# Rotated inputs through three modulated attention and MLP layers

A Trainium2 kernel in raw Bass, and a series of changes to it. Each change is traced through the code, then its result is given.

After a rotation stage, `layers` runs L = 3 layers over B = 16 batch items, with every engine executing its own prologue, `half_step` calls and epilogue, so that the MLP of one step overlaps the attention of the next. Each layer's weights arrive as NP = 15 pieces through SLOTS = 3 staging slots, loaded by GpSimd DMAs, and are split into a float32r high part and a low remainder. The vector engine converts w_in (pieces 0 to 2) and w_down (11 to 14) and counts them on `s_v_high` and `s_v_low`; the scalar engine makes the high parts of w_out and w_up (3 to 10) and GpSimd their low parts, counted on `s_w_high` and `s_w_low`. Explicit semaphore counts order the engines, and `converted(n, l)` turns a piece and a layer into the count to wait for.

## The inputs

The reference program's inputs, by name, type and shape:

~~~text
x: float32 [16, 256, 288]
cond_1152: float32 [16, 288]
L0_cond_P: float32 [288, 64]
L0_cond_W: float32 [2016, 288]
L0_cond_b: float32 [2016]
L1_cond_W_qkv: float32 [288, 864]
L1_cond_b_qkv: float32 [864]
L1_cond_W_proj: float32 [288, 288]
L1_cond_b_proj: float32 [288]
L1_cond_W_fc1: float32 [288, 1152]
L1_cond_b_fc1: float32 [1152]
L1_cond_W_fc2: float32 [1152, 288]
L1_cond_b_fc2: float32 [288]
L1_cond_W_ada: float32 [288, 1728]
L1_cond_b_ada: float32 [1728]
L2_cond_qkv_w: float32 [288, 864]
L2_cond_qkv_b: float32 [864]
L2_cond_out_w: float32 [288, 288]
L2_cond_out_b: float32 [288]
L2_cond_w1: float32 [288, 1152]
L2_cond_b1: float32 [1152]
L2_cond_w2: float32 [1152, 288]
L2_cond_b2: float32 [288]
L2_cond_ada_w: float32 [288, 1728]
L2_cond_ada_b: float32 [1728]
L3_cond_w_qkv: float32 [288, 864]
L3_cond_b_qkv: float32 [864]
L3_cond_w_proj: float32 [288, 288]
L3_cond_b_proj: float32 [288]
L3_cond_w_fc1: float32 [288, 1152]
L3_cond_b_fc1: float32 [1152]
L3_cond_w_fc2: float32 [1152, 288]
L3_cond_b_fc2: float32 [288]
L3_cond_w_ada: float32 [288, 1728]
L3_cond_b_ada: float32 [1728]
~~~

## The kernel

This version passes the check below. Parts that the changes do not touch are left out, as marked.

~~~python
from contextlib import ExitStack
import concourse.bass as bass
from concourse import mybir
F32 = mybir.dt.float32
F32R = mybir.dt.float32r
ALU = mybir.AluOpType
ACT = mybir.ActivationFunctionType
AX = mybir.AxisListType
P = 128
B, T, C = 16, 256, 288
R = 64
L = 3
H = 16
HD = C // H
KC, NCH = 96, 3
FF = 4 * C
NPAIR = B // 2
SQUARINGS = 8
EPS = 1e-6
MOD_KINDS = (0, 3, 1, 4)
STACK = KC + 2
STACK_LOW = slice(R, KC + 1)
MOD_WIDTH = 2 * P + KC
GATE_START = 4 * MOD_WIDTH
ADA = GATE_START + 2 * C
NG = H // 4
NF = FF // P
QK_ROWS, QK_TILES = 7 * HD, 5
PAIR = 2 * HD
V_START = QK_ROWS * QK_TILES
IN_COLS = V_START + C
QK_USES, UP_USES = 3, 5
PAIR_ROWS, SHIFTED_ROWS = 6 * HD, 6 * HD + 2
SCALE = float(HD) ** -0.5
def rotation_setup(nc, dram, keep):
    mods, u_twice, g_rot = keep["mods"], keep["u_twice"], keep["g_rot"]
    ident = keep["ident"]
    with ExitStack() as ctx:
        def sb(name, shape, dt=F32):
            return ctx.enter_context(nc.sbuf_tensor(name, shape, dt))
        def sem(name):
            return ctx.enter_context(nc.semaphore(name))
# ... lines 43 to 74 left out
        qr_ps = ctx.enter_context(nc.psum_tensor("qr_ps", [P, 2, 512], F32))
        ps_a = ctx.enter_context(nc.psum_tensor("ps_a", [P, 2, 512], F32))
        ps_b = ctx.enter_context(nc.psum_tensor("ps_b", [P, 2, 512], F32))
        ada_ps = ctx.enter_context(nc.psum_tensor("ada_ps", [P, 2, 512], F32))
# ... lines 79 to 115 left out
        EARLY, PER_ROUND = R - 6 * SQUARINGS, 6
        SQUARED = ((0,), (1, 2), (3,), (4,), (5, 6), (7,))
# ... lines 118 to 289 left out
        def _(dve):
            V = nc.vector
# ... lines 292 to 383 left out
            def blocks(ps):
                return ps[:, :, :].rearrange("p h (n c) -> p (h n) c", c=P)
            def scaled_sum(out, in0, scalar, in1, op=ALU.add):
                return V.scalar_tensor_tensor(out=out[:, :, :], in0=in0, scalar=scalar, in1=in1, op0=ALU.mult, op1=op)
# ... lines 388 to 431 left out
def apply_rotation(nc, dram, keep):
    ident, u_twice, g_rot = keep["ident"], keep["u_twice"], keep["g_rot"]
    with ExitStack() as ctx:
        def sb(name, shape, dt=F32):
            return ctx.enter_context(nc.sbuf_tensor(name, shape, dt))
        def sem(name):
            return ctx.enter_context(nc.semaphore(name))
        AHEAD = 4
# ... lines 440 to 444 left out
        xt_ps = [ctx.enter_context(nc.psum_tensor(f"xt_ps{i}", [P, 2, 512], F32)) for i in range(2)]
        z_ps = ctx.enter_context(nc.psum_tensor("z_ps", [P, 2, 512], F32))
        d_ps = ctx.enter_context(nc.psum_tensor("d_ps", [P, 2, 512], F32))
# ... lines 448 to 458 left out
        PRE_D, PRE_OUT, PRE_Z = 2, 2, 1
# ... lines 460 to 465 left out
        def follows(m, k, n):
            return not isinstance(m, int) or AHEAD * m + k + n < B
# ... lines 468 to 559 left out
def layers(nc, dram, keep):
    dram["sum_scratch"] = nc.dram_tensor("sum_scratch", (4, 2 * 512), F32, kind="Internal").ap()
    ident, mods = keep["ident"], keep["mods"]
    with ExitStack() as ctx:
        def sb(name, shape, dt=F32):
            return ctx.enter_context(nc.sbuf_tensor(name, shape, dt))
        def sem(name):
            return ctx.enter_context(nc.semaphore(name))
        SLOTS = 3
# ... lines 569 to 605 left out
        scores = [ctx.enter_context(nc.psum_tensor(f"scores{i}", [P, 2, 2, T], F32)) for i in range(2)]
        pv_ps = ctx.enter_context(nc.psum_tensor("pv_ps", [P, 512], F32))
        mlp2_ps = ctx.enter_context(nc.psum_tensor("mlp2_ps", [P, 512], F32))
        att_ps = ctx.enter_context(nc.psum_tensor("att_ps", [P, 512], F32))
        mlp_ps = ctx.enter_context(nc.psum_tensor("mlp_ps", [P, 512], F32))
# ... lines 611 to 675 left out
        PIECES_A, PIECES_B = 16 * 9, 16 * 15
        PRE_EXP, PRE_PV, G_PRE, PRE2, PRE = 2, 2, 2, 2, 1
        TRS = 2
        def qk_rows_of(m):
            return QK_ROWS if m < 2 else 3 * PAIR
        def piece(name, high, low, low_rows, view, rows, cols):
            return dict(name=name, high=high, low=low, low_rows=low_rows, view=view, rows=rows, cols=cols)
# ... lines 683 to 699 left out
        NP = len(pieces)
        OF = {name: range(a, b) for name, a, b in (("w_in", 0, 3), ("w_out", 3, 5), ("w_up", 5, 11), ("w_down", 11, 15))}
        BY_VECTOR = [*OF["w_in"], *OF["w_down"]]
        BY_OTHERS = [*OF["w_out"], *OF["w_up"]]
        def converted(n, l):
            made = BY_VECTOR if n in BY_VECTOR else BY_OTHERS
            return len(made) * l + made.index(n) + 1
# ... lines 707 to 719 left out
        def conversion(n, rows):
            p = pieces[n]
            if p["name"] != "w_in":
                return [(p["high"][rows], p["low"][rows], staged(n)[rows])]
            return list(zip(qkv_order(p["high"][rows], False), qkv_order(p["low"][rows], False),
                            qkv_order(staged(n)[rows], True)))
# ... lines 726 to 741 left out
        def neighbours(l, b):
            start = isinstance(l, int) and isinstance(b, int) and l == 0 and b == 0
            final = isinstance(l, int) and isinstance(b, int) and l == L - 1
            return not start, not (final and b >= B - 1), not (final and b >= B - 2)
        def at(b, n):
            return isinstance(b, int) and b == n
        @block.sync
        def _(sp):
# ... lines 750 to 764 left out
            def head_into_stack(j, par, part, src, row, units, signal, key=True):
                dest = slice(PAIR * j + HD * par, PAIR * j + HD * par + HD)
                stack = k_stack[dest, units, par, :] if key else q_stack[dest, units, :]
                sp.dma_start(stack.bitcast(F32), qk[part][row:row + HD, src, :].bitcast(F32)).then_inc(signal, 16)
            Q_PARTS, K_PARTS = (0, 1, 0), (0, 0, 1)
            def stacks(it, first=False):
                hold(s_qk_lo, 3 * it + 3)
                if not first:
# ... lines 773 to 779 left out
                for j in range(3):
                    into_stack(j, Q_PARTS[j], slice(0, 2), slice(2 * PAIR, 3 * PAIR), slice(5, 7), s_stack_b)
                    for par in range(2):
                        head_into_stack(j, par, Q_PARTS[j], slice(par, par + 1), 3 * PAIR, slice(7, 8), s_stack_b, key=False)
                for j in range(3):
                    for par in range(2):
# ... lines 786 to 792 left out
            def store(it, b):
                hold(s_x_out, 2 * it + 2 + PRE2)
                sp.dma_start(dram["out"][b], x_out[:, :, :]).then_inc(s_x_st, 16)
            def gate(it, tile, which, signal, free, count):
                hold(free, count)
                row = gate_rows[bass.ds(it, 1), which * C:(which + 1) * C]
                sp.dma_start(tile[:, :], row.rearrange("a c -> (a c)").partition_broadcast(P)).then_inc(signal, 16)
            def prologue():
                load_x_in(1, 1)
                sp.wait_ge(s_kinit, 5)
                stacks(0, first=True)
                negated_maxima(0)
            def half_step(l, b):
                it = l * B + b
                before, after, after_next = neighbours(l, b)
                hold(s_x_one, 2 * it + PRE)
                sp.dma_start(x_mid[:, :, :], dram["out"][b]).then_inc(s_xmid, 16)
                gate(it, gate_a, 0, s_gate_a, s_proj_gated, 2 * it + PRE)
                if after_next:
                    load_x_in(it + 2, (b + 2) % B if isinstance(b, int) else b + 2)
                if after:
                    stacks(it + 1)
# ... lines 815 to 817 left out
                if before:
                    store(it - 1, (b - 1) % B if isinstance(b, int) else b - 1)
            def epilogue():
                store(L * B - 1, B - 1)
# ... lines 822 to 824 left out
        def _(pool):
            tt = nc.gpsimd.tensor_tensor
            nc.gpsimd.memset(minus_half[:, :], -0.5).then_inc(s_half, 1)
            for sm in (s_x_one, s_o_lo, s_hlo_m):
                pool.sem_inc(sm, PRE)
            pool.sem_inc(s_x_out, PRE2)
            pool.sem_inc(s_g_lo, G_PRE)
            pool.wait_ge(s_half, 1)
            def inverse_deviation(order, it):
                pool.wait_ge(s_var[order], 2 * it + 2)
                pool.sem_inc(s_tick[1], 1)
                nc.gpsimd.tensor_scalar(rstd[:, 0, :], mean_var[:, :, 1], EPS, None, ALU.add).then_inc(s_pow[order], 1)
                pool.wait_ge(s_pow[order], it + 1)
                tt(rstd[:, 1, :], rstd[:, 0, :], minus_half[:, :], ALU.pow).then_inc(s_rstd[order], 1)
            def low(out, full, high, signal):
                tt(out, full, high.bitcast(F32), ALU.subtract).then_inc(signal, 1)
            def stage(l, n):
                src = dram[pieces[n]["name"]][bass.ds(l, 1)]
                if pieces[n]["name"] == "b_down":
                    src = src.rearrange("l p c -> (l p) c")
                else:
                    src = src.rearrange("l p a c -> (l p) a c")[pieces[n]["view"]]
                pool.dma_start(staged(n), src).then_inc(s_stage[n % SLOTS], 16)
            def low_weights(name, l, which=None, last_layer=False):
                for n in OF[name] if which is None else [OF[name][k] for k in which]:
                    p = pieces[n]
                    rows = p["low_rows"]
                    pool.wait_ge(s_w_high, converted(n, l))
                    for high, low_part, full in conversion(n, rows):
                        last = tt(low_part, full, high.bitcast(F32), ALU.subtract)
                    last.then_inc(s_w_low, 1)
                    follower = (l, n + SLOTS) if n + SLOTS < NP else (l + 1, n % SLOTS)
                    pool.wait_ge(s_w_low, converted(n, l))
                    if n + SLOTS < NP or not last_layer:
                        stage(*follower)
            def stage_behind(l, which, last_layer=False):
                for n in which:
                    pool.wait_ge(s_v_low, converted(n, l))
                    if n + SLOTS < NP:
                        stage(l, n + SLOTS)
                    elif not last_layer:
                        stage(l + 1, n % SLOTS)
            def attention_low(it):
                pool.wait_ge(s_hhi_a, 3 * it + 2)
                low(h_att[1][:, :, :], h_full[:, 0:2, :], h_att[0][:, 0:2, :], s_hlo_a)
            def prologue():
                for n in range(SLOTS):
                    stage(0, n)
                inverse_deviation(0, 0)
                nc.gpsimd.memset(v_sb[:, :, :, :], 1.0).then_inc(s_init, 1)
                nc.gpsimd.memset(k_stack[:, :, :, :].bitcast(F32), 0.0).then_inc(s_kinit, 1)
                stage_behind(0, OF["w_in"])
                attention_low(0)
                inverse_deviation(0, 1)
                low_weights("w_out", 0)
                attention_low(1)
            def half_step(l, b):
                it = l * B + b
                before, after, after_next = neighbours(l, b)
                if before:
                    add_attention(it - 1)
                    inverse_deviation(1, it - 1)
                if at(b, 0) and before:
                    low_weights("w_out", l)
                if at(b, 1):
                    low_weights("w_up", l, (0, 1, 2))
                if before:
                    mlp_low(it - 1)
                if after_next:
                    inverse_deviation(0, it + 2)
                if at(b, 1):
                    low_weights("w_up", l, (3, 4, 5))
                    stage_behind(l, OF["w_down"][0:1])
                if before:
                    for n in range(UP_USES):
                        hidden_low(it - 1, n)
                if at(b, 1):
                    stage_behind(l, OF["w_down"][1:4], last_layer=isinstance(l, int) and l == L - 1)
                for half in range(2):
                    pool.wait_ge(s_o, 2 * it + half + 1)
                    tt(o_full[:, half, :], o_full[:, half, :], inv_sum[:, half, :], ALU.mult).then_inc(s_o_norm, 1)
                for half in range(2):
                    pool.wait_ge(s_o_norm, 2 * it + half + 1)
                    low(o_att[1][:, half, :], o_full[:, half, :], o_att[0][:, half, :], s_o_lo)
                if after_next:
                    attention_low(it + 2)
                if at(b, B - 2) and after_next:
                    stage_behind(l + 1, OF["w_in"])
                if before:
                    add_mlp(it - 1)
            def add_attention(it):
                pool.wait_ge(s_xmid, 16 * it + 16)
                for t in range(2):
                    pool.wait_ge(s_proj_gated, 2 * it + t + 1 + PRE)
                    tt(x_one[:, t, :], x_mid[:, t, :], gated[:, t, :], ALU.add).then_inc(s_x_one, 1)
            def mlp_low(it):
                pool.wait_ge(s_hhi_m, 3 * it + 2)
                low(h_mlp[1][:, :, :], h_full[:, 0:2, :], h_mlp[0][:, 0:2, :], s_hlo_m)
            def hidden_low(it, n):
                tiles = slice(2 * n, min(2 * n + 2, NF))
                width = (tiles.stop - tiles.start) * T
                pool.wait_ge(s_gelu, 2 * (UP_USES * it + n + 1))
                low(hidden[1][:, tiles, :].rearrange("p a t -> p (a t)"), g_full[:, n % 2, 0:width],
                    hidden[0][:, tiles, :].rearrange("p a t -> p (a t)"), s_g_lo)
            def add_mlp(it):
                for t in range(2):
                    pool.wait_ge(s_down_gated, 2 * it + t + 1 + PRE2)
                    if t == 0:
                        pool.wait_ge(s_x_st, 16 * it + 16 * B)
                    tt(x_out[:, t, :], x_one[:, t, :], gated[:, t, :], ALU.add).then_inc(s_x_out, 1)
            def epilogue():
                it = L * B - 1
                add_attention(it)
                inverse_deviation(1, it)
                mlp_low(it)
                for n in range(UP_USES):
                    hidden_low(it, n)
                add_mlp(it)
            whole_run(pool, prologue, half_step, epilogue)
        @block.scalar
        def _(act):
# ... lines 946 to 950 left out
            evict = nc.scalar.activation
            def high_weights(name, l, which=None):
                for n in OF[name] if which is None else [OF[name][k] for k in which]:
                    act.wait_ge(s_stage[n % SLOTS], 16 * (l * (NP // SLOTS) + n // SLOTS + 1))
                    for high, _, full in conversion(n, slice(0, pieces[n]["rows"])):
                        last = evict(high, full, ACT.Copy)
                    last.then_inc(s_w_high, 1)
            def attention_modulate(it, chunks, a_before, m_before):
                if 0 in chunks:
                    if a_before is not None:
                        act.wait_ge(s_hlo_a, a_before)
                        act.wait_ge(s_hhi_a, 3 * a_before)
                    if m_before is not None:
                        act.wait_ge(s_hlo_m, m_before + PRE)
                        act.wait_ge(s_hhi_m, 3 * m_before)
                for c in chunks:
                    act.wait_ge(s_tr_a, TRS * it + c // 2 + 1)
                    rows = P if c < 2 else KC
                    bank = att_ps if c < 2 else pv_ps
                    evict(h_full[0:rows, c, :], bank[0:rows, (c % 2) * T:(c % 2 + 1) * T], ACT.Identity,
                          scale=mods[0:rows, 2, c, bass.ds(it, 1)], bias=mods[0:rows, 0, c, bass.ds(it, 1)])\
                        .then_inc(s_h_a, 1)
            def qk_high(it, n):
                act.wait_ge(s_qk_ps, QK_USES * it + n + 1)
                if n == 0:
                    act.wait_ge(s_stack_a, PIECES_A * it + 16)
                    act.wait_ge(s_stack_b, PIECES_B * it + 16)
                tiles = slice(2 * n, min(2 * n + 2, QK_TILES))
                rows = qk_rows_of(2 * n)
                width = (tiles.stop - tiles.start) * T
                evict(qk[0][0:rows, tiles, :].rearrange("p a t -> p (a t)"), qk_bank[n][0:rows, 0:width], ACT.Copy)\
                    .then_inc(s_qk_hi, 1)
            def v_evict(it, kt):
                act.wait_ge(s_v_ps, 2 * it + kt + 1 + PRE)
                if kt == 0:
                    act.wait_ge(s_pv, NG * it + PRE_PV)
                evict(v_sb[:, kt, :, 0:HD], att_ps[:, 0:C].rearrange("p (h d) -> p h d", d=HD), ACT.Copy)\
                    .then_inc(s_v, 1)
# ... lines 989 to 992 left out
            def exponentials(it, u):
                act.wait_ge(s_st, 8 * it + u + 1 + PRE)
                products = max((u - 4) // 2 + 1, 0)
                act.wait_ge(s_pv, NG * it + products + PRE_PV)
                evict(probs[:, u % 4, :, :, :], scores[u % 2][:, :, :, :], ACT.Exp, scale=SCALE)\
                    .then_inc(s_exp, 1)
            def copy_o(it, half):
                act.wait_ge(s_pv, NG * it + 2 * half + 2 + PRE_PV)
                act.wait_ge(s_o_lo, 2 * it + PRE)
                evict(o_full[:, half, :], pv_ps[:, :], ACT.Copy).then_inc(s_o_full, 1)
            def load_table(function):
                evict(warm[:, :], ident[:, 0:1], function)
            def gather_sums(it):
                act.wait_ge(s_o_full, 2 * it + 2 + PRE)
                act.dma_start(dram["sum_scratch"], o_full[HD:P:32, :, :].rearrange("i h t -> i (h t)"))\
                   .then_inc(s_sum_st, 16)
# ... lines 1009 to 1011 left out
            def store_inverse(it):
                act.wait_ge(s_inv, it + 1)
                act.dma_start(dram["inv_scratch"].rearrange("i (j e) -> (i j) e", e=32), inv_few[:, :])\
                  .then_inc(s_inv_st, 16)
            def spread_inverse(it, parts):
                act.wait_ge(s_inv_st, 16 * it + 16)
                for i in parts:
                    act.dma_start(inv_sum[32 * i:32 * i + 32, :, :].rearrange("d h t -> d (h t)"),
                                  dram["inv_scratch"][i].partition_broadcast(32)).then_inc(s_inv_ld, 16)
            def gelu(it, n):
                act.wait_ge(s_up, UP_USES * it + n + 1 + PRE)
                act.wait_ge(s_g_lo, UP_USES * it + max(n - 1, 0) + G_PRE)
                if n == 0:
                    act.wait_ge(s_down, 2 * it + PRE)
                tiles = slice(2 * n, min(2 * n + 2, NF))
                width = (tiles.stop - tiles.start) * T
                bank = up_bank[n % 2]
                evict(g_full[:, n % 2, 0:width], bank[:, 0:width], ACT.Gelu_apprx_tanh).then_inc(s_gelu, 1)
                evict(hidden[0][:, tiles, :].rearrange("p a t -> p (a t)"), bank[:, 0:width], ACT.Gelu_apprx_tanh)\
                    .then_inc(s_gelu, 1)
            def prologue():
                attention_modulate(0, (0, 1, 2), None, None)
                for n in range(QK_USES):
                    qk_high(0, n)
                act.wait_ge(s_init, 5)
                act.wait_ge(s_kinit, 5)
                for kt in range(2):
                    v_evict(0, kt)
                attention_modulate(1, (0, 1, 2), 1, None)
                high_weights("w_out", 0)
            def half_step(l, b):
                it = l * B + b
                before, after, after_next = neighbours(l, b)
                negate_maxima(it)
                for n in range(3):
                    if after:
                        qk_high(it + 1, n)
                    if n < 2:
                        if at(b, 1):
                            high_weights("w_up", l, (n + 1,))
                        exponentials(it, n)
                for u in range(2, 5):
                    exponentials(it, u)
                    if at(b, 0) and before and u == 3:
                        act.wait_ge(s_proj, 2 * it + PRE)
                        high_weights("w_out", l)
                exponentials(it, 5)
                copy_o(it, 0)
                if at(b, 1):
                    high_weights("w_up", l, (3,))
                exponentials(it, 6)
                if at(b, 1):
                    high_weights("w_up", l, (4,))
                exponentials(it, 7)
                copy_o(it, 1)
                gather_sums(it)
                if at(b, 1):
                    high_weights("w_up", l, (5,))
                if after:
                    v_evict(it + 1, 0)
                if before:
                    load_table(ACT.Gelu_apprx_tanh)
                    gelu(it - 1, 0)
                load_sums(it)
                if after:
                    v_evict(it + 1, 1)
                if before:
                    for n in range(1, UP_USES):
                        gelu(it - 1, n)
                        if n == 2:
                            store_inverse(it)
                        if n == 3:
                            spread_inverse(it, (0, 1))
                    spread_inverse(it, (2, 3))
                    load_table(ACT.Exp)
                else:
                    store_inverse(it)
                    spread_inverse(it, range(4))
                if after_next:
                    attention_modulate(it + 2, (0, 1, 2), None if before else it + 2, it if before else None)
                if at(b, 0):
                    high_weights("w_up", l, (0,))
            def epilogue():
                it = L * B - 1
                for n in range(UP_USES):
                    gelu(it, n)
            whole_run(act, prologue, half_step, epilogue)
        @block.tensor
        def _(pe):
            mm = nc.tensor.matmul
            pe.sem_inc(s_st, PRE)
            pe.sem_inc(s_down, PRE)
            pe.sem_inc(s_pv, PRE_PV)
            for sm in (s_v_ps, s_up, s_max_ps, s_proj):
# ... lines 1106 to 1108 left out
            def split(out, high, low_part, weights, steps, start=True, stop=True):
                n, total = 0, 3 * len(steps)
                for s in steps:
                    a, c = s
                    for left, w in ((high, 0), (high, 1), (low_part, 0)):
                        last = mm(out, a(left), c(weights[w]), start=start and n == 0, stop=stop and n == total - 1)
                        n += 1
                return last
# ... lines 1117 to 1121 left out
            def transposes(it, bank, chunks, done):
                for c in chunks:
                    for t in range(2):
                        width = P if c < 2 else KC
                        last = nc.tensor.transpose(bank[0:width, (c % 2) * T + t * P:(c % 2) * T + (t + 1) * P],
                                                   x_hat[:, t, c * P:c * P + width], ident[:, :])
                last.then_inc(done, 1)
            def attention_transposes(it, v_before=True):
                pe.wait_ge(s_xhat_a, 4 * it + 4)
                if v_before:
                    pe.wait_ge(s_v, 2 * it + PRE)
                    pe.wait_ge(s_o_full, 2 * it - 2 + PRE)
                transposes(it, att_ps, (0, 1), s_tr_a)
                transposes(it, pv_ps, (2,), s_tr_a)
            def mlp_transposes(it, qk_between):
                pe.wait_ge(s_xhat_m, 4 * it + 4)
                if qk_between:
                    pe.wait_ge(s_qk_lo, QK_USES * (it + 2) + 2)
                else:
                    pe.wait_ge(s_proj_gated, 2 * it + 2 + PRE)
                transposes(it, mlp_ps, (0, 1), s_tr_m)
                transposes(it, mlp2_ps, (2,), s_tr_m)
            def qk_tiles(it, n, m_between=True):
                if n == 0:
                    pe.wait_ge(s_hlo_a, it + 1)
                    pe.wait_ge(s_hhi_a, 3 * it + 3)
                    pe.wait_ge(s_neg, it + PRE)
                    pe.wait_ge(s_h_a, NCH * it + NCH)
                elif n == 1:
                    if m_between:
                        pe.wait_ge(s_proj_gated, 2 * it - 3 + PRE)
                    elif it > 0:
                        pe.wait_ge(s_qk_lo, QK_USES * it)
                else:
                    pe.wait_ge(s_qk_lo, QK_USES * it + 1)
                for m in range(2 * n, min(2 * n + 2, QK_TILES)):
                    cols = slice(m * QK_ROWS, m * QK_ROWS + qk_rows_of(m))
                    for count, (w, h) in enumerate(channel_steps(w_in, h_att)):
                        last = mm(qk_bank[n][0:cols.stop - cols.start, (m % 2) * T:(m % 2 + 1) * T], w[:, cols], h,
                                  start=count == 0, stop=count == 6)
                last.then_inc(s_qk_ps, 1)
            def values(it, kt):
                if kt == 0:
                    pe.wait_ge(s_qk_lo, QK_USES * it + QK_USES)
                else:
                    pe.wait_ge(s_v, 2 * it + 1 + PRE)
                for count, (w, h) in enumerate(channel_steps(w_in, h_att)):
                    last = mm(att_ps[:, 0:C], h[:, kt * P:(kt + 1) * P], w[:, V_START:IN_COLS],
                              start=count == 0, stop=count == 6)
                last.then_inc(s_v_ps, 1)
            def score_unit(it, u):
                if u == 0:
                    pe.wait_ge(s_stack_a, PIECES_A * (it + 1) + 16)
                if u == 5:
                    pe.wait_ge(s_stack_b, PIECES_B * (it + 1) + 16)
                if u < 2:
                    pe.wait_ge(s_exp, 8 * it - 1 + u + PRE_EXP)
                else:
                    pe.wait_ge(s_max, 8 * it + u - 1)
                r = slice(0, PAIR_ROWS)
                for par in range(2):
                    for qt in range(2):
                        last = mm(scores[u % 2][:, par, qt, :], q_stack[r, u, qt * P:(qt + 1) * P],
                                  k_stack[r, u, par, :], start=True, stop=True)
                last.then_inc(s_score, 1)
            def maxima_transposes(it, after):
                pe.wait_ge(s_max, 8 * it + 8)
                pe.wait_ge(s_h_a, NCH * (it + 2 if after else it + 1))
                pe.wait_ge(s_v, 2 * it + 2 + PRE)
                for qt in range(2):
# ... lines 1192 to 1223 left out
            def up(it, n):
                if n == 0:
                    pe.wait_ge(s_hlo_m, it + 1 + PRE)
                    pe.wait_ge(s_hhi_m, 3 * it + 3)
                    pe.wait_ge(s_h_m, NCH * it + NCH)
                elif n == 1:
                    pe.wait_ge(s_proj_gated, 2 * it + 2 + PRE)
                else:
                    pe.wait_ge(s_gelu, 2 * (UP_USES * it + n - 1))
                for m in range(2 * n, min(2 * n + 2, NF)):
                    for count, (w, h) in enumerate(channel_steps(w_up, h_mlp)):
                        last = mm(up_bank[n % 2][:, (m % 2) * T:(m % 2 + 1) * T], w[:, m * P:(m + 1) * P], h,
                                  start=count == 0, stop=count == 6)
                last.then_inc(s_up, 1)
            def down(it, t, part):
                if part == 0:
                    if t == 0:
                        pe.wait_ge(s_gelu, 2 * (UP_USES * it + UP_USES))
                    mm(token_bank[t][:, 0:C], ones[:, :], b_down[:, :], start=True, stop=False)
                tiles = range(3 * part, 3 * part + 3)
                pe.wait_ge(s_g_lo, UP_USES * it + tiles[-1] // 2 + 1 + G_PRE)
                last = split(token_bank[t][:, 0:C], hidden[0], hidden[1], w_down,
                             [(lambda h, m=m: h[:, m, t * P:(t + 1) * P], lambda w, m=m: w[:, m, :]) for m in tiles],
                             start=False, stop=part == 2)
                if part == 2:
                    last.then_inc(s_down, 1)
            def weights_ready(name, l):
                n = OF[name].stop - 1
                pe.wait_ge(s_v_low if n in BY_VECTOR else s_w_low, converted(n, l))
            def prologue():
                attention_transposes(0, v_before=False)
                weights_ready("w_in", 0)
                for n in range(QK_USES):
                    qk_tiles(0, n, m_between=False)
                values(0, 0)
                values(0, 1)
                attention_transposes(1)
                for u in range(8):
                    score_unit(0, u)
            def half_step(l, b):
                it = l * B + b
                before, after, after_next = neighbours(l, b)
                if before:
                    if at(b, 1):
                        weights_ready("w_out", l)
                    projection(it - 1, 0)
                maxima_transposes(it, after)
                if before:
                    projection(it - 1, 1)
                if after and at(b, B - 1):
                    weights_ready("w_in", l + 1)
                for n in range(3):
                    if after:
# ... lines 1277 to 1288 left out
                shifted_unit(it, 7)
                weighted_values(it, 2)
                weighted_values(it, 3)
                m = it - 1
                if before:
                    if at(b, 1):
                        pe.wait_ge(s_w_low, converted(OF["w_up"][2], l))
                    up(m, 0)
                if after:
                    values(it + 1, 1)
                if before:
                    for n in range(1, UP_USES):
                        if at(b, 1) and n == 2:
                            weights_ready("w_up", l)
                        up(m, n)
                if after:
                    score_unit(it + 1, 0)
                    score_unit(it + 1, 1)
                if after_next:
                    attention_transposes(it + 2)
                if at(b, 1):
                    weights_ready("w_down", l)
                for n in range(6):
                    if before:
# ... lines 1313 to 1315 left out
            def epilogue():
                it = L * B - 1
                projection(it, 0)
                projection(it, 1)
                mlp_transposes(it, False)
                for n in range(UP_USES):
                    up(it, n)
                for t in range(2):
                    for part in range(3):
                        down(it, t, part)
            whole_run(pe, prologue, half_step, epilogue)
        @block.vector
        def _(dve):
# ... lines 1329 to 1344 left out
            def x_hats(order, it, x_tile, done):
                dve.wait_ge(s_var[order], 2 * it + 2)
                dve.wait_ge(s_rstd[order], it + 1)
                for t in range(2):
                    for out, part in ((x_hat[:, t, 0:C], x_tile[:, t, :]),
                                      (x_hat[:, t, C:MOD_WIDTH].rearrange("p (n c) -> p n c", n=2),
                                       x_tile[:, t, 2 * P:C].unsqueeze(1).to_broadcast([P, 2, C - 2 * P]))):
                        nc.vector.tensor_scalar(out, part, mean_var[:, t, 0:1], rstd[:, 1, t:t + 1],
                                                ALU.subtract, ALU.mult).then_inc(done, 1)
            def attention_norm(it):
                def ready(t):
                    if t == 0:
                        dve.wait_ge(s_xin, 16 * it + 16)
                norm(0, it, x_in, ready, s_xhat_a)
# ... lines 1359 to 1365 left out
            def attention_high(it):
                dve.wait_ge(s_h_a, NCH * it + NCH)
                dve.wait_ge(s_v_ps, 2 * it + PRE)
                high(h_att[0], it, s_hhi_a)
            def qk_low(it, n):
                dve.wait_ge(s_qk_hi, QK_USES * it + n + 1)
                tiles = slice(2 * n, min(2 * n + 2, QK_TILES))
                rows = qk_rows_of(2 * n)
                width = (tiles.stop - tiles.start) * T
                tt(qk[1][0:rows, tiles, :].rearrange("p a t -> p (a t)"), qk_bank[n][0:rows, 0:width],
                   qk[0][0:rows, tiles, :].rearrange("p a t -> p (a t)").bitcast(F32), ALU.subtract)\
                    .then_inc(s_qk_lo, 1)
            def convert_weights(l, which):
                for n in which:
                    dve.wait_ge(s_stage[n % SLOTS], 16 * (l * (NP // SLOTS) + n // SLOTS + 1))
                    for high, _, full in conversion(n, slice(0, pieces[n]["rows"])):
                        last = nc.vector.tensor_copy(high, full)
                    last.then_inc(s_v_high, 1)
                for n in which:
                    dve.wait_ge(s_v_high, converted(n, l))
                    for high, low_part, full in conversion(n, pieces[n]["low_rows"]):
                        last = tt(low_part, full, high.bitcast(F32), ALU.subtract)
                    last.then_inc(s_v_low, 1)
            def unit_max(it, u):
                dve.wait_ge(s_score, 8 * it + u + 1)
                if u == 0:
                    dve.wait_ge(s_max_ps, it + PRE)
                nc.vector.tensor_reduce(out=maxima[:, :, :, u].rearrange("p q r -> p r q"), in_=scores[u % 2][:, :, :, :],
                                        axis=AX.X, op=ALU.max).then_inc(s_max, 1)
            def inverse(it):
                dve.wait_ge(s_sum, 16 * it + 16)
                nc.vector.reciprocal(inv_few[:, :], sums[:, :]).then_inc(s_inv, 1)
            def normalise(it):
                dve.wait_ge(s_inv_ld, 64 * it + 64)
                dve.wait_ge(s_proj, 2 * it + PRE)
                for half in range(2):
                    tt(o_att[0][:, half, :], o_full[:, half, :], inv_sum[:, half, :], ALU.mult).then_inc(s_o, 1)
# ... lines 1403 to 1410 left out
            def mlp_modulate(it, h_before):
                dve.wait_ge(s_hlo_a, h_before)
                for c in range(NCH):
                    dve.wait_ge(s_tr_m, TRS * it + c // 2 + 1 + PRE)
                    rows = P if c < 2 else KC
                    dve.sem_inc(s_tick[2], 1)
                    bank = mlp_ps if c < 2 else mlp2_ps
                    nc.vector.tensor_scalar(h_full[0:rows, c, :], bank[0:rows, (c % 2) * T:(c % 2 + 1) * T],
                                            mods[0:rows, 3, c, bass.ds(it, 1)], mods[0:rows, 1, c, bass.ds(it, 1)],
# ... lines 1420 to 1424 left out
            def gate_down(it, t):
                if t == 0:
                    dve.wait_ge(s_gate_f, 16 * it + 16)
                dve.wait_ge(s_down, 2 * it + t + 1 + PRE)
                tt(gated[:, t, :], token_bank[t][:, 0:C], gate_f[:, :], ALU.mult).then_inc(s_down_gated, 1)
            def prologue():
                attention_norm(0)
                x_hats(0, 0, x_in, s_xhat_a)
                convert_weights(0, OF["w_in"])
                attention_high(0)
                dve.wait_ge(s_init, 5)
                dve.wait_ge(s_kinit, 1)
                last_rows = slice(P - 32, P)
                ones_rows = v_sb[last_rows].rearrange("p k h d -> p (k h d)").rearrange("p (u t) -> p u t", t=T)
                for par in range(2):
                    for u in (0, 4):
                        nc.vector.tensor_scalar(k_stack[last_rows, u:u + 4, par, :], ones_rows,
                                                ident[last_rows, PAIR_ROWS + par:PAIR_ROWS + par + 1], None,
                                                ALU.mult).then_inc(s_kinit, 1)
                for n in range(QK_USES):
                    qk_low(0, n)
                attention_norm(1)
                dve.wait_ge(s_tr_a, TRS)
                x_hats(0, 1, x_in, s_xhat_a)
                attention_high(1)
                for u in range(8):
                    unit_max(0, u)
            def half_step(l, b):
                it = l * B + b
                before, after, after_next = neighbours(l, b)
                if before:
                    gate_projection(it - 1)
# ... lines 1457 to 1459 left out
                if before:
                    dve.wait_ge(s_tr_a, TRS * (it + 2 if after else it + 1))
                    x_hats(1, it - 1, x_one, s_xhat_m)
                if after:
                    qk_low(it + 1, 1)
                    qk_low(it + 1, 2)
                if before:
                    mlp_modulate(it - 1, it + 2 if after else it + 1)
                    mlp_high(it - 1)
                if after_next:
                    attention_norm(it + 2)
                if after_next:
                    dve.wait_ge(s_tr_a, TRS * (it + 2))
                    dve.wait_ge(s_tr_m, TRS * it + PRE)
                    x_hats(0, it + 2, x_in, s_xhat_a)
                if at(b, 1):
                    convert_weights(l, OF["w_down"][0:3])
                inverse(it)
                if at(b, 1):
                    convert_weights(l, OF["w_down"][3:4])
                if at(b, B - 2) and after_next:
                    dve.wait_ge(s_v_ps, 2 * it + 4 + PRE)
                    convert_weights(l + 1, OF["w_in"])
                for u in range(8):
                    if u == 3:
                        normalise(it)
                    if u == 6 and after_next:
                        attention_high(it + 2)
                    if u == 6 and before:
                        gate_down(it - 1, 0)
                    if after:
# ... lines 1491 to 1493 left out
            def epilogue():
                it = L * B - 1
                gate_projection(it)
                mlp_norm(it)
                dve.wait_ge(s_tr_a, TRS * (it + 1))
                x_hats(1, it, x_one, s_xhat_m)
                mlp_modulate(it, it + 1)
                mlp_high(it)
                gate_down(it, 0)
                gate_down(it, 1)
# ... lines 1504 to 1529 left out
_LAYERS = [
# ... lines 1531 to 1540 left out
def _layout(np, inputs):
# ... lines 1542 to 1552 left out
    return {
# ... lines 1554 to 1558 left out
        "w_ada": pick("ada", _modulation),
        "w_in": pick("qkv", _stacked),
        "w_out": pick("out", _by_head),
        "w_up": pick("up", _stacked),
        "w_down": np.stack([a[w["down"][0]].reshape(NF, P, C).transpose(1, 0, 2) for w in _LAYERS]),
        "b_down": b_down,
        "ident": np.eye(P, dtype=f),
# ... lines 1566 to 1568 left out
def build(nc, dram):
    dram["v_scratch"] = nc.dram_tensor("v_scratch", (B, R * R), F32, kind="Internal").ap()
    dram["gate_scratch"] = nc.dram_tensor("gate_scratch", (L, B, 2 * C), F32, kind="Internal").ap()
    dram["qk_scratch"] = nc.dram_tensor("qk_scratch", (2, 2, H // 2, 2, HD, T), F32, kind="Internal").ap()
    dram["inv_scratch"] = nc.dram_tensor("inv_scratch", (4, 2 * 512), F32, kind="Internal").ap()
    with ExitStack() as ctx:
        def sb(name, shape):
            return ctx.enter_context(nc.sbuf_tensor(name, shape, F32))
        keep = {"ident": sb("ident", [P, P]), "mods": sb("mods", [P, 4, 3, L * B])}
        with ExitStack() as inner:
            for name, shape in (("u_twice", [KC, NCH, P]), ("g_rot", [P, NPAIR, C])):
                keep[name] = inner.enter_context(nc.sbuf_tensor(name, shape, F32))
# ... lines 1581 to 1583 left out
def kernel(**inputs):
# ... lines 1585 to 1590 left out
    for name, a in _layout(_np, inputs).items():
        arrays[f"in_{name}"] = _np.ascontiguousarray(a)
        dram[name] = nc.dram_tensor(f"in_{name}", a.shape, _mybir.dt.from_np(a.dtype), kind="ExternalInput").ap()
    dram["out"] = nc.dram_tensor("out_x", (B, P, 2, C), F32, kind="ExternalOutput").ap()
# ... lines 1595 to 1599 left out
~~~

## The check

Each version is built for the chip and then run in the instruction-level simulator with its race detector on. The run must end, and the outputs must be finite and agree with the reference within bounds. A version can fail by a data race (a PSUM bank conflict among them), a semaphore race, a deadlock, NaN or inf, wrong values, a read of memory that it has not written, or a refusal by the build. The simulator fills memory that was never written with NaN and refuses most reads of bytes that still belong to an earlier tile.

## Change 1, to the kernel above

~~~diff
--- before.py
+++ after.py
@@ -857,8 +857,8 @@
                     pool.wait_ge(s_w_low, converted(n, l))
                     if n + SLOTS < NP or not last_layer:
                         stage(*follower)
-            def stage_behind(l, which, last_layer=False):
-                for n in which:
+            def stage_behind(name, l, last_layer=False):
+                for n in OF[name]:
                     pool.wait_ge(s_v_low, converted(n, l))
                     if n + SLOTS < NP:
                         stage(l, n + SLOTS)
@@ -873,7 +873,7 @@
                 inverse_deviation(0, 0)
                 nc.gpsimd.memset(v_sb[:, :, :, :], 1.0).then_inc(s_init, 1)
                 nc.gpsimd.memset(k_stack[:, :, :, :].bitcast(F32), 0.0).then_inc(s_kinit, 1)
-                stage_behind(0, OF["w_in"])
+                stage_behind("w_in", 0)
                 attention_low(0)
                 inverse_deviation(0, 1)
                 low_weights("w_out", 0)
@@ -894,12 +894,11 @@
                     inverse_deviation(0, it + 2)
                 if at(b, 1):
                     low_weights("w_up", l, (3, 4, 5))
-                    stage_behind(l, OF["w_down"][0:1])
                 if before:
                     for n in range(UP_USES):
                         hidden_low(it - 1, n)
                 if at(b, 1):
-                    stage_behind(l, OF["w_down"][1:4], last_layer=isinstance(l, int) and l == L - 1)
+                    stage_behind("w_down", l, last_layer=isinstance(l, int) and l == L - 1)
                 for half in range(2):
                     pool.wait_ge(s_o, 2 * it + half + 1)
                     tt(o_full[:, half, :], o_full[:, half, :], inv_sum[:, half, :], ALU.mult).then_inc(s_o_norm, 1)
@@ -909,7 +908,7 @@
                 if after_next:
                     attention_low(it + 2)
                 if at(b, B - 2) and after_next:
-                    stage_behind(l + 1, OF["w_in"])
+                    stage_behind("w_in", l + 1)
                 if before:
                     add_mlp(it - 1)
             def add_attention(it):
@@ -1055,18 +1054,14 @@
                     if at(b, 0) and before and u == 3:
                         act.wait_ge(s_proj, 2 * it + PRE)
                         high_weights("w_out", l)
+                    if at(b, 1):
+                        high_weights("w_up", l, (u + 1,))
                 exponentials(it, 5)
                 copy_o(it, 0)
-                if at(b, 1):
-                    high_weights("w_up", l, (3,))
                 exponentials(it, 6)
-                if at(b, 1):
-                    high_weights("w_up", l, (4,))
                 exponentials(it, 7)
                 copy_o(it, 1)
                 gather_sums(it)
-                if at(b, 1):
-                    high_weights("w_up", l, (5,))
                 if after:
                     v_evict(it + 1, 0)
                 if before:
@@ -1375,13 +1370,13 @@
                 tt(qk[1][0:rows, tiles, :].rearrange("p a t -> p (a t)"), qk_bank[n][0:rows, 0:width],
                    qk[0][0:rows, tiles, :].rearrange("p a t -> p (a t)").bitcast(F32), ALU.subtract)\
                     .then_inc(s_qk_lo, 1)
-            def convert_weights(l, which):
-                for n in which:
+            def convert_weights(name, l):
+                for n in OF[name]:
                     dve.wait_ge(s_stage[n % SLOTS], 16 * (l * (NP // SLOTS) + n // SLOTS + 1))
                     for high, _, full in conversion(n, slice(0, pieces[n]["rows"])):
                         last = nc.vector.tensor_copy(high, full)
                     last.then_inc(s_v_high, 1)
-                for n in which:
+                for n in OF[name]:
                     dve.wait_ge(s_v_high, converted(n, l))
                     for high, low_part, full in conversion(n, pieces[n]["low_rows"]):
                         last = tt(low_part, full, high.bitcast(F32), ALU.subtract)
@@ -1430,7 +1425,7 @@
             def prologue():
                 attention_norm(0)
                 x_hats(0, 0, x_in, s_xhat_a)
-                convert_weights(0, OF["w_in"])
+                convert_weights("w_in", 0)
                 attention_high(0)
                 dve.wait_ge(s_init, 5)
                 dve.wait_ge(s_kinit, 1)
@@ -1473,13 +1468,11 @@
                     dve.wait_ge(s_tr_m, TRS * it + PRE)
                     x_hats(0, it + 2, x_in, s_xhat_a)
                 if at(b, 1):
-                    convert_weights(l, OF["w_down"][0:3])
+                    convert_weights("w_down", l)
                 inverse(it)
-                if at(b, 1):
-                    convert_weights(l, OF["w_down"][3:4])
                 if at(b, B - 2) and after_next:
                     dve.wait_ge(s_v_ps, 2 * it + 4 + PRE)
-                    convert_weights(l + 1, OF["w_in"])
+                    convert_weights("w_in", l + 1)
                 for u in range(8):
                     if u == 3:
                         normalise(it)
~~~

The change makes stage_behind and convert_weights take a whole weight by name, so w_down's four pieces are handled in one call, and moves the scalar engine's last w_up conversions into the exponentials loop. Two things are to be checked: whether each s_stage wait in convert_weights is met by a load not itself waiting on that call's later s_v_low, and whether w_up's earlier s_stage waits can be met there.

Pieces 11 and 14 share slot 2, so at l = 0 `convert_weights("w_down", l)` waits for `s_stage[2]` at 64 and then at 80, both in its high loop. The load that brings 80 is issued by `stage_behind` after `s_v_low` reaches `converted(11, 0)` = 4. w_in left it at 3, and the fourth increment stands in the low loop, behind the wait for 80. Vector and GpSimd block each other.

The scalar conversions at u = 2, 3, 4 take pieces 8, 9, 10 and wait for 48, 64, 64. GpSimd loads these behind pieces 5 to 7, whose high parts are converted ahead of `exponentials(it, 1)`, so those waits are met.

GpSimd stops even before `stage_behind`, which now follows the `hidden_low` loop. At it = 1, `hidden_low(0, 3)` needs `s_gelu` at 8. Three `gelu` calls have made 6, and `store_inverse(1)` then waits for `s_inv` at 2. `inverse(0)` gave 1; `inverse(1)` follows `convert_weights` on the vector engine, which waits for GpSimd's load. The circle is closed.

Verdict: it deadlocks.

Result: the version deadlocked.

~~~text
DeadlockException: Deadlock detected!
simulate(): machine quiescent with 7 timeline(s) still parked — deadlock:
  Core 0: ACT waits for DVE, DVE waits for PL, PL waits for ACT.
  The program has branches, so an instruction said to be still to come may never run.
  Core 0: ACT is stuck at I-4532 (DMACopy, kernel.py:1013): s_inv (Sem207) is 1 and must be >= 2. DVE I-10731 (Reciprocal, kernel.py:1392) would add 1, but comes 10 instructions after I-10707, where DVE is stuck; 8 more instructions would add to it.
  Core 0: DVE is stuck at I-10707 (TensorCopy, kernel.py:1377): s_stage2 (Sem162) is 64 and must be >= 80. PL I-3336 (DMACopy, kernel.py:847) adds 16 on each pass of its loop, and PL is stuck in that loop at I-3431; 7 more instructions would add to it.
[cut]
~~~

## Change 2, to the kernel above

~~~diff
--- before.py
+++ after.py
@@ -1030,6 +1030,7 @@
                 evict(hidden[0][:, tiles, :].rearrange("p a t -> p (a t)"), bank[:, 0:width], ACT.Gelu_apprx_tanh)\
                     .then_inc(s_gelu, 1)
             def prologue():
+                high_weights("w_in", 0)
                 attention_modulate(0, (0, 1, 2), None, None)
                 for n in range(QK_USES):
                     qk_high(0, n)
@@ -1055,18 +1056,17 @@
                     if at(b, 0) and before and u == 3:
                         act.wait_ge(s_proj, 2 * it + PRE)
                         high_weights("w_out", l)
+                    if at(b, 1):
+                        high_weights("w_up", l, (u + 1,))
                 exponentials(it, 5)
                 copy_o(it, 0)
-                if at(b, 1):
-                    high_weights("w_up", l, (3,))
                 exponentials(it, 6)
                 if at(b, 1):
-                    high_weights("w_up", l, (4,))
+                    act.wait_ge(s_down, 2 * it - 2 + PRE)
+                    high_weights("w_down", l, (0,))
                 exponentials(it, 7)
                 copy_o(it, 1)
                 gather_sums(it)
-                if at(b, 1):
-                    high_weights("w_up", l, (5,))
                 if after:
                     v_evict(it + 1, 0)
                 if before:
@@ -1077,6 +1077,8 @@
                     v_evict(it + 1, 1)
                 if before:
                     for n in range(1, UP_USES):
+                        if at(b, 1) and n in (1, 2):
+                            high_weights("w_down", l, (1,) if n == 1 else (2, 3))
                         gelu(it - 1, n)
                         if n == 2:
                             store_inverse(it)
@@ -1089,6 +1091,8 @@
                     spread_inverse(it, range(4))
                 if after_next:
                     attention_modulate(it + 2, (0, 1, 2), None if before else it + 2, it if before else None)
+                if at(b, B - 2) and after_next:
+                    high_weights("w_in", l + 1)
                 if at(b, 0):
                     high_weights("w_up", l, (0,))
             def epilogue():
~~~

The scalar engine gains high_weights calls for all of w_in and w_down beside the vector engine's unchanged convert_weights, and its last w_up conversions move into the exponentials loop. Two things are to be checked: whether every access to a staging slot and its high part is ordered between both engines and stage_behind's reload, and whether s_w_high reaches converted(n, l) only once that piece's high part is written.

Piece 0 of w_in lies in slot 0, and its load raises `s_stage[0]` to 16. The new `high_weights("w_in", 0)` opens the scalar prologue: it waits for 16 and writes the piece's high part. The vector engine's `convert_weights(0, OF["w_in"])` waits for the same 16 and copies into the same high part. The scalar call signals only `s_w_high`, for which `low_weights` on GpSimd waits and the vector code does not. The Trainium skill's page "Trainium Architecture — The Big Picture" says that engines run in parallel and synchronize only through semaphores, so these writes are unordered. `stage_behind` reloads slot 0 once `s_v_low` is 1, which does not cover the scalar read either.

`low_weights("w_out", 0)` waits for `s_w_high` at 1 and 2, and the three w_in increments supply both before `high_weights("w_out", 0)`, the last line of the scalar prologue. That is a second fault. GpSimd reaches it only after `stage_behind` has seen three `s_v_low` increments, so after the vector copies of w_in. The double write of w_in's first high part is met first.

Verdict: it fails with a data race.

Result: the version failed with a data race.

~~~text
RaceCondition: Single-core race (core 0)
WRITE(w_in0) without proper synchronization with prior op WRITE(w_in0) which is Activation instruction #252, but this WRITE is only synchronized with Activation instructions through #251.
Prior Instruction I-4255 : ACT Activation wait:S[s_stage0]>=16 out=[dt.float32r@w_in0_set:[[2754, 128], [126, 5], [1, 36]]] in=[dt.float32@staging_set:[[2592, 128], [1, 180]], 0, 1, 0] func=ActivationFunctionType.Copy 
Current Instruction I-10452 : DVE TensorCopy wait:S[s_stage0]>=16 out=[dt.float32r@w_in0_set:[[2754, 128], [126, 5], [1, 36]]] in=[dt.float32@staging_set:[[2592, 128], [1, 180]]] 
~~~

## Change 3, to the kernel above

~~~diff
--- before.py
+++ after.py
@@ -1055,18 +1055,14 @@
                     if at(b, 0) and before and u == 3:
                         act.wait_ge(s_proj, 2 * it + PRE)
                         high_weights("w_out", l)
+                    if at(b, 1):
+                        high_weights("w_up", l, (u + 1,))
                 exponentials(it, 5)
                 copy_o(it, 0)
-                if at(b, 1):
-                    high_weights("w_up", l, (3,))
                 exponentials(it, 6)
-                if at(b, 1):
-                    high_weights("w_up", l, (4,))
                 exponentials(it, 7)
                 copy_o(it, 1)
                 gather_sums(it)
-                if at(b, 1):
-                    high_weights("w_up", l, (5,))
                 if after:
                     v_evict(it + 1, 0)
                 if before:
@@ -1292,15 +1288,15 @@
                 m = it - 1
                 if before:
                     if at(b, 1):
-                        pe.wait_ge(s_w_low, converted(OF["w_up"][2], l))
+                        weights_ready("w_up", l)
                     up(m, 0)
                 if after:
                     values(it + 1, 1)
                 if before:
                     for n in range(1, UP_USES):
-                        if at(b, 1) and n == 2:
-                            weights_ready("w_up", l)
                         up(m, n)
+                    if at(b, 1):
+                        weights_ready("w_down", l)
                 if after:
                     score_unit(it + 1, 0)
                     score_unit(it + 1, 1)
~~~

The scalar engine converts the last three w_up pieces inside the exponentials loop, and the tensor engine waits for all of w_up before up(m, 0) and for w_down before score_unit. Two things are to be checked: whether w_up's s_w_low count can be reached without anything that follows up(m, 0), and whether w_down's s_v_low count can be reached without score_unit(it + 1, 0) or attention_transposes(it + 2).

`weights_ready("w_up", l)` asks `s_w_low` for `converted(10, l)` = 8l + 8, all raised by GpSimd's `low_weights`. Pieces 8 to 10 need the scalar conversions at u = 2, 3, 4 and slots loaded behind pieces 5 to 7, whose high parts are made ahead of `exponentials(it, 1)`. Between the two `low_weights` calls GpSimd runs `mlp_low(it - 1)`, which `up(m, 0)` already awaits through `s_hlo_m`, and `inverse_deviation(0, it + 2)`, fed by `attention_norm(it + 2)`. The scalar engine's first `gelu` of the step stands behind these conversions, and the step's last `shifted_unit` and `weighted_values` calls are issued ahead of `up(m, 0)`, so the exponentials do not wait on it either. No `up` result of this step enters this chain, so the count is reached. The layer before has finished its `up` calls by then, since the scalar engine's `gelu` calls in step b = 0 wait for them through `s_up`.

`weights_ready("w_down", l)` asks `s_v_low` for 7l + 7. Both vector conversions stand ahead of the `unit_max` loop. Before them, `s_tr_a` must reach `TRS * (it + 2)`, which the transposes through it + 1 supply. Pieces 11 to 13 are loaded by `low_weights`, and piece 14 by `stage_behind(l, OF["w_down"][0:1])` at 7l + 4, ahead of `hidden_low`. `inverse(it)` in between follows `load_sums(it)`, which comes after `gelu(it - 1, 0)` and so needs `up(m, 0)`, already issued. Neither `score_unit(it + 1, 0)` nor `attention_transposes(it + 2)` is needed.

Verdict: it passes the check.

Result: the version passed the check.

## Change 4, on top of change 3

~~~diff
--- before.py
+++ after.py
@@ -1073,6 +1073,8 @@
                     v_evict(it + 1, 1)
                 if before:
                     for n in range(1, UP_USES):
+                        if at(b, 1) and n in (1, 2):
+                            high_weights("w_down", l, (1,) if n == 1 else (2, 3))
                         gelu(it - 1, n)
                         if n == 2:
                             store_inverse(it)
@@ -1085,6 +1087,8 @@
                     spread_inverse(it, range(4))
                 if after_next:
                     attention_modulate(it + 2, (0, 1, 2), None if before else it + 2, it if before else None)
+                if at(b, B - 2) and after_next:
+                    high_weights("w_in", l + 1)
                 if at(b, 0):
                     high_weights("w_up", l, (0,))
             def epilogue():
@@ -1244,11 +1248,10 @@
                 if part == 2:
                     last.then_inc(s_down, 1)
             def weights_ready(name, l):
-                n = OF[name].stop - 1
-                pe.wait_ge(s_v_low if n in BY_VECTOR else s_w_low, converted(n, l))
+                pe.wait_ge(s_w_low, NP * l + OF[name].stop)
             def prologue():
+                weights_ready("w_in", 0)
                 attention_transposes(0, v_before=False)
-                weights_ready("w_in", 0)
                 for n in range(QK_USES):
                     qk_tiles(0, n, m_between=False)
                 values(0, 0)
@@ -1288,15 +1291,15 @@
                 m = it - 1
                 if before:
                     if at(b, 1):
-                        weights_ready("w_up", l)
+                        pe.wait_ge(s_w_low, converted(OF["w_up"][2], l))
                     up(m, 0)
                 if after:
                     values(it + 1, 1)
                 if before:
                     for n in range(1, UP_USES):
+                        if at(b, 1) and n == 2:
+                            weights_ready("w_up", l)
                         up(m, n)
-                    if at(b, 1):
-                        weights_ready("w_down", l)
                 if after:
                     score_unit(it + 1, 0)
                     score_unit(it + 1, 1)
~~~

The scalar engine gains high_weights calls for w_down and w_in, weights_ready waits on s_w_low with a count over all pieces, and the tensor engine's w_up and w_down waits move. Two things are to be checked: whether the scalar engine's writes of w_down and w_in are ordered with convert_weights, and whether s_w_low receives enough increments to reach NP * l + OF[name].stop at every weights_ready.

In step b = 1 the scalar engine now writes the high parts of pieces 12 to 14, and at b = B - 2 those of the next w_in. `convert_weights` writes the same parts behind the same `s_stage` counts, and no semaphore orders one writer's copies behind the other's. These writes are unordered, but they lie inside `half_step`.

`s_w_low` is raised only in `low_weights`, for pieces 3 to 10, eight a layer; `convert_weights` still raises `s_v_low`. `NP * l + OF[name].stop` asks for 3, 5, 11 and 15 in layer 0. For w_in that is 3, while `low_weights("w_out", 0)` in GpSimd's prologue can give 2.

The wait for 3 now opens the tensor prologue, with `s_w_low` at 0. GpSimd's first increment stands behind `attention_low(0)`, which waits for `s_hhi_a` at 2. The vector engine's `attention_high(0)` waits for `s_h_a` at 3. The scalar `attention_modulate(0, ...)` waits for `s_tr_a` at 1, and `attention_transposes(0, v_before=False)` follows the tensor engine's wait. All four stop in their prologues, so the double writes are never reached.

Verdict: it deadlocks.

Result: the version deadlocked.

~~~text
DeadlockException: Deadlock detected!
simulate(): machine quiescent with 9 timeline(s) still parked — deadlock:
  Core 0: DVE waits for ACT, ACT waits for PE, PE waits for PL, PL waits for DVE.
  The program has branches, so an instruction said to be still to come may never run.
  Core 0: DVE is stuck at I-10465 (EventSemaphore, just before kernel.py:1360): s_h_a (Sem183) is 0 and must be >= 3. ACT I-4255 (Activation, kernel.py:970) would add 1, but ACT is stuck at it; 29 more instructions would add to it.
  Core 0: ACT is stuck at I-4255 (Activation, kernel.py:970): s_tr_a (Sem181) is 0 and must be >= 1. PE I-6048 (Matmult, kernel.py:1126) would add 1, but comes 4 instructions after I-6044, where PE is stuck; 19 more instructions would add to it.
[cut]
~~~

## Change 5, on top of change 3

~~~diff
--- before.py
+++ after.py
@@ -1288,15 +1288,15 @@
                 m = it - 1
                 if before:
                     if at(b, 1):
-                        weights_ready("w_up", l)
+                        pe.wait_ge(s_w_low, converted(OF["w_up"][2], l))
                     up(m, 0)
                 if after:
                     values(it + 1, 1)
                 if before:
                     for n in range(1, UP_USES):
+                        if at(b, 1) and n == 2:
+                            weights_ready("w_up", l)
                         up(m, n)
-                    if at(b, 1):
-                        weights_ready("w_down", l)
                 if after:
                     score_unit(it + 1, 0)
                     score_unit(it + 1, 1)
~~~

The tensor engine again waits for three w_up pieces before up(m, 0) and the rest before up(m, 2), and drops the w_down wait ahead of score_unit. Two things are to be checked: whether up(m, 0) and up(m, 1) read only columns covered by the first s_w_low wait, and whether the pieces high_weights awaits in the exponentials loop are staged without needing later scalar work.

`up(m, n)` reads at most two blocks of P columns, starting at block 2n, so `up(m, 0)` and `up(m, 1)` read columns 0 to 511 of FF = 1152, and `up(m, 2)` starts at 512. The first wait is `converted(OF["w_up"][2], l)` = 8l + 5, pieces 5 to 7; the wait before `up(m, 2)` is 8l + 8. The piece boundaries are not printed, but the kernel above, which passes the check, has the same two waits, and there GpSimd's low writes of pieces 8 to 10 also have no order against `up(m, 0)` or `up(m, 1)`. Those pieces therefore lie outside their columns, and the moved scalar calls change no address. `down` keeps `weights_ready("w_down", l)` behind `attention_transposes(it + 2)`.

At u = 2, 3, 4 the scalar engine waits for pieces 8, 9, 10, which GpSimd loads as soon as `s_w_low` covers 5, 6, 7. Those need `s_w_high` at 8l + 3 to 8l + 5: piece 5 is converted at the end of step b = 0, and pieces 6 and 7 ahead of `exponentials(it, 0)` and `exponentials(it, 1)`. `add_attention(it - 1)`, earlier on GpSimd, follows `gate_projection(it - 1)`, the vector engine's first call of the step, and `inverse_deviation(1, it - 1)` follows the MLP norm, which the vector engine runs ahead of `qk_low(it + 1, 1)`. No later scalar work enters.

Verdict: it passes the check.

Result: the version passed the check.
